# Rework of the per-edge gate and softplus stage in the message loop, with a shorter pipeline across the scalar, vector and tensor engines

A Trainium2 kernel in raw Bass, reviewed for correctness before it was run.

## The reference

~~~python
import numpy as np
import jax
import jax.numpy as jnp
def _softmax(x, axis=-1):
    return jax.nn.softmax(x, axis=axis)
def _gelu(x):
    return jax.nn.gelu(x, approximate=True)
def _silu(x):
    return jax.nn.silu(x)
def _sigmoid(x):
    return jax.nn.sigmoid(x)
def _layernorm(x, axis=-1, eps=1e-05):
    m = jnp.mean(x, axis=axis, keepdims=True)
    v = jnp.var(x, axis=axis, keepdims=True)
    return (x - m) / jnp.sqrt(v + eps)
def _scatter_add(tgt, idx, src, axis=0):
    return tgt.at[idx].add(src)
def _segment_sum(src, seg, n):
    return jax.ops.segment_sum(src, seg, n)
kernel_name = 'mk_gnn_resnorm_d1_gnn_r8_7d9113'
def setup_inputs(seed: int=0):
    np.random.seed(seed)
    _w = jnp.asarray
    def _rec_inputs():
        import jax
        import jax.numpy as jnp
        _gk = jax.random.key(seed)
        x = -0.000202 + 1 * jax.random.normal(jax.random.fold_in(_gk, 1), (6250, 128), jnp.float32)
        src = jax.random.randint(jax.random.fold_in(_gk, 2), (100000,), 0, 6250, jnp.int32)
        dst = jax.random.randint(jax.random.fold_in(_gk, 3), (100000,), 0, 6250, jnp.int32)
        _o = jnp.argsort(dst, stable=True)
        src = src[_o]
        dst = dst[_o]
        edge_attr_10 = 0.000254407 + 0.99978 * jax.random.normal(jax.random.fold_in(_gk, 11), (100000, 10), jnp.float32)
        return (x, src, dst, edge_attr_10)
    x, src, dst, edge_attr_10 = _rec_inputs()
    def _L0_gnn_setup():
        import jax, jax.numpy as jnp
        import numpy as np
        N_NODES = 6250
        N_EDGES = 100000
        NODE_DIM = 128
        EDGE_DIM = 10
        IN_DIM = 2 * NODE_DIM + EDGE_DIM
        BN_EPS = 1e-05
        key = jax.random.key(seed)
        ks = jax.random.split(key, 8)
        h = jax.random.normal(ks[0], (N_NODES, NODE_DIM), dtype=jnp.float32)
        edge_index = jax.random.randint(ks[1], (2, N_EDGES), 0, N_NODES, dtype=jnp.int64)
        edge_feat = jax.random.normal(ks[2], (N_EDGES, EDGE_DIM), dtype=jnp.float32)
        scale = 1.0 / np.sqrt(IN_DIM)
        gate_w = jax.random.normal(ks[3], (IN_DIM, NODE_DIM), dtype=jnp.float32) * scale
        gate_b = jax.random.normal(ks[4], (NODE_DIM,), dtype=jnp.float32) * scale
        cand_w = jax.random.normal(ks[5], (IN_DIM, NODE_DIM), dtype=jnp.float32) * scale
        cand_b = jax.random.normal(ks[6], (NODE_DIM,), dtype=jnp.float32) * scale
        bn_gamma = jnp.ones((NODE_DIM,), dtype=jnp.float32)
        bn_beta = jnp.zeros((NODE_DIM,), dtype=jnp.float32)
        return {'h': h, 'edge_index': edge_index, 'edge_feat': edge_feat, 'gate_w': gate_w, 'gate_b': gate_b, 'cand_w': cand_w, 'cand_b': cand_b, 'bn_gamma': bn_gamma, 'bn_beta': bn_beta}
    _L0_gnn_all = _L0_gnn_setup()
    _L0_gnn_in = {k: v for k, v in _L0_gnn_all.items() if k in ('gate_w', 'gate_b', 'cand_w', 'cand_b', 'bn_gamma', 'bn_beta')}
    del _L0_gnn_all
    return {'x': x, 'src': src, 'dst': dst, 'edge_attr_10': edge_attr_10, 'L0_gnn_gate_w': _L0_gnn_in['gate_w'], 'L0_gnn_gate_b': _L0_gnn_in['gate_b'], 'L0_gnn_cand_w': _L0_gnn_in['cand_w'], 'L0_gnn_cand_b': _L0_gnn_in['cand_b'], 'L0_gnn_bn_gamma': _L0_gnn_in['bn_gamma'], 'L0_gnn_bn_beta': _L0_gnn_in['bn_beta']}
def reference(x, src, dst, edge_attr_10, L0_gnn_gate_w, L0_gnn_gate_b, L0_gnn_cand_w, L0_gnn_cand_b, L0_gnn_bn_gamma, L0_gnn_bn_beta):
    import jax
    import jax.numpy as jnp
    def _L0_gnn_ref(h, edge_index, edge_feat, gate_w, gate_b, cand_w, cand_b, bn_gamma, bn_beta):
        import jax, jax.numpy as jnp
        import numpy as np
        N_NODES = 6250
        N_EDGES = 100000
        NODE_DIM = 128
        EDGE_DIM = 10
        IN_DIM = 2 * NODE_DIM + EDGE_DIM
        BN_EPS = 1e-05
        src = edge_index[0]
        dst = edge_index[1]
        z = jnp.concatenate([h[src], h[dst], edge_feat], axis=1)
        g = jax.nn.sigmoid(z @ gate_w + gate_b)
        c = jax.nn.softplus(z @ cand_w + cand_b)
        m = g * c
        agg = jax.ops.segment_sum(m, src, num_segments=h.shape[0])
        mean = jnp.mean(agg, axis=0)
        var = jnp.var(agg, axis=0)
        agg_bn = (agg - mean) * jax.lax.rsqrt(var + BN_EPS) * bn_gamma + bn_beta
        return jax.nn.softplus(h + agg_bn)
    edge_index = jnp.stack([src, dst])
    x = _layernorm(x + _L0_gnn_ref(x, edge_index, edge_attr_10, L0_gnn_gate_w, L0_gnn_gate_b, L0_gnn_cand_w, L0_gnn_cand_b, L0_gnn_bn_gamma, L0_gnn_bn_beta), axis=-1)
    return x
_drawn_inputs = setup_inputs
def setup_inputs(seed=0):
    import zlib
    import numpy as np
    out = dict(_drawn_inputs(seed))
    spreads = {'L0_gnn_bn_gamma': (1.0, 0.2), 'L0_gnn_bn_beta': (0.0, 0.1)}
    factors = {'L0_gnn_gate_b': 8.0, 'L0_gnn_cand_b': 8.0}
    for name, (base, spread) in spreads.items():
        noise = np.random.default_rng([zlib.crc32(name.encode()), seed]).standard_normal(out[name].shape)
        drawn = base * np.exp(spread * noise) if base else spread * noise
        out[name] = jnp.asarray(drawn.astype(out[name].dtype))
    for name, factor in factors.items():
        out[name] = (out[name] * factor).astype(out[name].dtype)
    return out
~~~

## The kernel before

This version passed the check below.

~~~python
from contextlib import ExitStack
import concourse.bass as bass
from concourse import mybir
P = 128
ALU = mybir.AluOpType
ACT = mybir.ActivationFunctionType
F32 = mybir.dt.float32
BF16 = mybir.dt.bfloat16
I32 = mybir.dt.int32
U32 = mybir.dt.uint32
AX_X = mybir.AxisListType.X
BN_EPS = 1e-5
LN_EPS = 1e-5
def gnn_kernel(nc, x, src, dst, edge_attr, gate_w, gate_b, cand_w, cand_b, gamma, beta, out):
    N, D = x.shape
    E, A = edge_attr.shape
    D2 = 2 * D
    NB = -(-N // P)
    LAST = N - (NB - 1) * P
    assert D == P and NB % 2 == 1 and NB % 7 == 0
    CH = 17
    EP = -(-E // (P * 2 * CH)) * 2 * CH
    TAIL = E - (P - 1) * EP
    assert 0 < TAIL <= EP
    STAGES = EP // CH
    COLS = [(0, 6 * CH), (6 * CH, EP)]
    REC = A + 2
    LO, DST = A, A + 1
    G = 4
    RING = 4
    OHR = 8
    tiles = (E + NB * (P - 1)) // P
    GROUPS = -(-tiles // (G * OHR)) * OHR
    T = GROUPS * G
    ITERS = GROUPS // OHR
    GROWS = G * P
    SPARE = T * P
    assert EP - TAIL <= P
    GH = G.bit_length() - 1
    FILL = 8
    FROWS = T // FILL
    NCH = 7
    CB = NB // NCH
    CW = CB * D
    with ExitStack() as ctx:
        def sb(name, shape, dt=F32):
            return ctx.enter_context(nc.sbuf_tensor(name, shape, dt))
        def psum(name, shape, dt=F32):
            return ctx.enter_context(nc.psum_tensor(name, shape, dt))
        def sem(name):
            return ctx.enter_context(nc.semaphore(name))
        records = nc.dram_tensor("records", [SPARE + GROWS * P // G, REC], F32, kind="Internal").ap()
        dst_table = nc.dram_tensor("dst_table", [NB * P, D2], F32, kind="Internal").ap()
        ident = sb("ident", [P, P])
        below = sb("below", [P, P])
        upto = sb("upto", [P, P])
        ones = sb("ones", [P, P])
        node_iota = sb("node_iota", [P, P])
        tile_iota = sb("tile_iota", [NB, T])
        w_src = sb("w_src", [P, D2])
        w_dst = sb("w_dst", [P, D2])
        w_edge = sb("w_edge", [A + 1, D2])
        gamma_row = sb("gamma_row", [1, D2])
        gb = sb("gb", [P, D2])
        src_i = sb("src_i", [P, EP], I32)
        dst_i = sb("dst_i", [P, EP], I32)
        lo_i = sb("lo_i", [P, EP], I32)
        lo_f = sb("lo_f", [P, EP])
        hi_f = sb("hi_f", [P, EP], BF16)
        eq = sb("eq", [P, EP], mybir.dt.int16)
        eqb = sb("eqb", [P, EP], BF16)
        cum = sb("cum", [P, EP])
        pos = sb("pos", [P, EP])
        row_i = sb("row_i", [P, EP], I32)
        count = sb("count", [P, NB])
        first = sb("first", [P, NB])
        total_f = sb("total_f", [NB, 1])
        total_i = sb("total_i", [NB, 1], I32)
        block_tiles = sb("block_tiles", [NB, 1])
        block_end = sb("block_end", [NB, 1])
        tiles_below = sb("tiles_below", [NB, NB])
        begun = sb("begun", [NB, T])
        tile_block = sb("tile_block", [1, T], I32)
        stage = sb("stage", [P, 2, CH, REC])
        stage_row = sb("stage_row", [P, 2, CH], I32)
        fill = sb("fill", [P, FROWS, REC])
        x_in = sb("x_in", [P, 2, D])
        x_t = sb("x_t", [P, 2, D])
        src_table = sb("src_table", [P, NB * D2])
        dst_out = sb("dst_out", [P, 2, D2])
        shared = sb("shared", [P, EP * A])
        attr = shared[:, :].rearrange("p (t a) -> p t a", a=A)
        rec = sb("rec", [P, RING, G, REC])
        dst_rows = sb("dst_rows", [P, RING, G, D2])
        hot = sb("hot", [P, OHR, G * P])
        hot_t = sb("hot_t", [P, 2, G * P])
        attr_t = sb("attr_t", [A + 1, 2, G * P])
        GW = G * D2
        z = shared[:, 0:2 * GW].rearrange("p (s w) -> p s w", s=2)
        neg = shared[:, 2 * GW:4 * GW].rearrange("p (s w) -> p s w", s=2)
        parts = shared[:, 4 * GW:6 * GW].rearrange("p (s w) -> p s w", s=2)
        message = shared[:, 6 * GW:7 * GW].rearrange("p (s w) -> p s w", s=2)
        assert 7 * GW <= EP * A
        agg = sb("agg", [P, NB * D])
        xs = src_table[:, 0:NB * D]
        sq = src_table[:, NB * D:2 * NB * D]
        mean = sb("mean", [P, D])
        rstd = sb("rstd", [P, D])
        node_mean = sb("node_mean", [P, NB])
        node_rstd = sb("node_rstd", [P, NB])
        z_ps = psum("z_ps", [P, 2, GW])
        hot_ps = psum("hot_ps", [P, G * P])
        attr_ps = psum("attr_ps", [P, G * P])
        sum_ps = psum("sum_ps", [P, 2, G * D])
        S = {}
        def mk(*names):
            for n in names:
                S[n] = sem(n)
            return [S[n] for n in names]
        (src_loaded, dst_loaded, attr_loaded, weights_loaded, consts_ready, seq_done) = mk(
            "src_loaded", "dst_loaded", "attr_loaded", "weights_loaded", "consts_ready", "seq_done")
        (cleared, src_split, counted, ranked, rows_ready, base_ps, base_step) = mk(
            "cleared", "src_split", "counted", "ranked", "rows_ready", "base_ps", "base_step")
        (filled, staged, taken_up, tile_blocks_ready, gb_ps, gb_ready) = mk(
            "filled", "staged", "taken_up", "tile_blocks_ready", "gb_ps", "gb_ready")
        scattered = [sem(f"scattered{i}") for i in range(2)]
        x_loaded = [sem(f"x_loaded{i}") for i in range(2)]
        dst_stored = [sem(f"dst_stored{i}") for i in range(2)]
        (x_turned, x_t_ready, table_ps, table_out) = mk("x_turned", "x_t_ready", "table_ps", "table_out")
        rec_loaded = [sem(f"rec_loaded{i}") for i in range(RING)]
        gathered = [sem(f"gathered{i}") for i in range(RING)]
        (hot_ready, turned, hot_t_ready, z_done, z_added, neg_ready, logs_ready, parts_ready, gate_ready,
         message_ready, summed, agg_added) = mk(
            "hot_ready", "turned", "hot_t_ready", "z_done", "z_added", "neg_ready", "logs_ready", "parts_ready",
            "gate_ready", "message_ready", "summed", "agg_added")
        (xs_loaded, col_sum, mean_ready, centered, squared, sq_sum, var_ready, std_ready, f_neg, f_log, f_y,
         f_sq, f_rstd, f_out, out_stored, nstep) = mk(
            "xs_loaded", "col_sum", "mean_ready", "centered", "squared", "sq_sum", "var_ready", "std_ready", "f_neg",
            "f_log", "f_y", "f_sq", "f_rstd", "f_out", "out_stored", "nstep")
        def after(eng, semaphore, value):
            if not isinstance(value, int) or value > 0:
                eng.wait_ge(semaphore, value)
        def steps(eng, lag, step):
            for u in range(OHR):
                step(0, u)
            with eng.Fori(1, ITERS) as it:
                for u in range(OHR):
                    step(it * OHR, u)
            for u in range(lag):
                step(GROUPS, u)
        def live(base, u, lag):
            return not isinstance(base, int) or 0 <= base + u - lag < GROUPS
        def fills(base, u, lag, inc):
            return base * (inc // RING) + ((u - lag) // RING + 1) * inc
        block = ctx.enter_context(nc.Block())
        @block.sync
        def _(sp):
            sp.wait_ge(cleared, 1)
            sp.dma_start(src_i[0:P - 1, :], src[0:(P - 1) * EP].rearrange("(p t) -> p t", t=EP)).then_inc(src_loaded, 16)
            sp.dma_start(src_i[P - 1:P, 0:TAIL], src[(P - 1) * EP:E].rearrange("(p t) -> p t", p=1)).then_inc(src_loaded, 16)
            def table_block(nb, b, rows=P):
                after(sp, x_turned, nb - 1)
                sp.dma_start(x_in[0:rows, b, :], x[bass.ds(nb * P, rows), :]).then_inc(x_loaded[b], 16)
            def table_store(nb, b):
                sp.wait_ge(table_out, nb * 2 + 2)
                sp.dma_start(dst_table[bass.ds(nb * P, P), :], dst_out[:, b, :]).then_inc(dst_stored[b], 16)
            table_block(0, 0)
            table_block(1, 1)
            sp.wait_ge(cleared, 4)
            sp.dma_start(dst_i[0:P - 1, :], dst[0:(P - 1) * EP].rearrange("(p t) -> p t", t=EP)).then_inc(dst_loaded, 16)
            sp.dma_start(dst_i[P - 1:P, 0:TAIL], dst[(P - 1) * EP:E].rearrange("(p t) -> p t", p=1)).then_inc(dst_loaded, 16)
            sp.dma_start(shared[0:P - 1, :], edge_attr[0:(P - 1) * EP, :].rearrange("(p t) a -> p (t a)", t=EP)).then_inc(attr_loaded, 16)
            sp.dma_start(shared[P - 1:P, 0:TAIL * A], edge_attr[(P - 1) * EP:E, :].rearrange("(p t) a -> p (t a)", p=1)).then_inc(attr_loaded, 16)
            with sp.Fori(0, (NB - 3) // 2) as i:
                table_block(i * 2 + 2, 0)
                table_store(i * 2, 0)
                table_block(i * 2 + 3, 1)
                table_store(i * 2 + 1, 1)
            table_block(NB - 1, 0, LAST)
            table_store(NB - 3, 0)
            table_store(NB - 2, 1)
            table_store(NB - 1, 0)
            for i in range(2):
                sp.wait_ge(scattered[i], 16 * EP // 2)
            rec_in = records[0:SPARE, :].rearrange("(g p j) c -> g p (j c)", p=P, j=G)
            def load_records(base, u):
                g, r = base + u, u % RING
                after(sp, z_added, g - RING + 1)
                sp.dma_start(rec[:, r, :, :].rearrange("p j c -> p (j c)"),
                             rec_in[bass.ds(g, 1)].rearrange("g p w -> (g p) w")).then_inc(rec_loaded[r], 16)
            steps(sp, 0, load_records)
            sp.wait_ge(z_done, GROUPS)
            sp.dma_start(xs[:, 0:(NB - 1) * D].rearrange("p (b d) -> p b d", d=D),
                         x[0:(NB - 1) * P, :].rearrange("(b p) d -> p b d", p=P)).then_inc(xs_loaded, 16)
            sp.dma_start(xs[0:LAST, (NB - 1) * D:NB * D], x[(NB - 1) * P:N, :]).then_inc(xs_loaded, 16)
            for c in range(NCH):
                sp.wait_ge(f_out, c + 1)
                b0, b1 = c * CB, min((c + 1) * CB, NB - 1)
                sp.dma_start(out[b0 * P:b1 * P, :].rearrange("(b p) d -> p b d", p=P),
                             agg[:, b0 * D:b1 * D].rearrange("p (b d) -> p b d", d=D)).then_inc(out_stored, 16)
            sp.dma_start(out[(NB - 1) * P:N, :], agg[0:LAST, (NB - 1) * D:NB * D]).then_inc(out_stored, 16)
            sp.wait_ge(out_stored, 16 * (NCH + 1))
            for b in range(2):
                sp.wait_ge(dst_stored[b], 16 * ((NB + 1 - b) // 2))
        @block.gpsimd
        def _(pool):
            pool.iota(node_iota[:, :], pattern=[[1, P]], base=0, channel_multiplier=0,
                      allow_small_or_imprecise_dtypes=True).then_inc(consts_ready, 1)
            pool.iota(tile_iota[:, :], pattern=[[1, T]], base=0, channel_multiplier=0,
                      allow_small_or_imprecise_dtypes=True).then_inc(consts_ready, 1)
            pool.iota(pos[:, :], pattern=[[1, EP]], base=SPARE - TAIL, channel_multiplier=0,
                      allow_small_or_imprecise_dtypes=True).then_inc(consts_ready, 1)
            pool.memset(ones[:, :], 1.0).then_inc(consts_ready, 1)
            pool.memset(attr_t[:, :, :], 1.0).then_inc(consts_ready, 1)
            pool.wait_ge(consts_ready, 5)
            pool.affine_select(out=ident[:, :], in_=ones[:, :], compare_op=ALU.is_equal, fill=0.0, base=0,
                               pattern=[[-1, P]], channel_multiplier=1).then_inc(consts_ready, 1)
            pool.affine_select(out=below[:, :], in_=ones[:, :], compare_op=ALU.is_gt, fill=0.0, base=0,
                               pattern=[[1, P]], channel_multiplier=-1).then_inc(consts_ready, 1)
            pool.affine_select(out=upto[:, :], in_=ones[:, :], compare_op=ALU.is_ge, fill=0.0, base=0,
                               pattern=[[1, P]], channel_multiplier=-1).then_inc(consts_ready, 1)
            pool.wait_ge(filled, 16 * FILL)
            with pool.Fori(0, STAGES // 2) as i:
                for h in range(2):
                    pool.wait_ge(staged, i * 8 + (h * 4 + 4))
                    pool.sem_inc(taken_up, 1)
                    for c in range(CH):
                        pool.indirect_dma_start(
                            out=records, out_offset=bass.IndirectOffsetOnAxis(ap=stage_row[:, h, c:c + 1], axis=0),
                            in_=stage[:, h, c, :], in_offset=None).then_inc(scattered[h], 16)
            def gather(g, r, it):
                pool.wait_ge(rec_loaded[r], it)
                pool.sem_inc(taken_up, 1)
                for j in range(G):
                    pool.indirect_dma_start(
                        out=dst_rows[:, r, j, :], out_offset=None, in_=dst_table,
                        in_offset=bass.IndirectOffsetOnAxis(ap=rec[:, r, j, DST:DST + 1].bitcast(I32), axis=0),
                    ).then_inc(gathered[r], 16)
            for b in range(2):
                pool.wait_ge(dst_stored[b], 16 * ((NB + 1 - b) // 2))
            with pool.Fori(0, GROUPS // RING) as it:
                for r in range(RING):
                    gather(it * RING + r, r, it * 16 + 16)
        @block.scalar
        def _(act):
            for k, (w, b) in enumerate(((gate_w, gate_b), (cand_w, cand_b))):
                cols = slice(k * D, (k + 1) * D)
                act.dma_start(w_src[:, cols], w[0:D, :]).then_inc(weights_loaded, 16)
                act.dma_start(w_dst[:, cols], w[D:2 * D, :]).then_inc(weights_loaded, 16)
                act.dma_start(w_edge[0:A, cols], w[2 * D:2 * D + A, :]).then_inc(weights_loaded, 16)
                act.dma_start(w_edge[A:A + 1, cols], b.rearrange("(a d) -> a d", a=1)).then_inc(weights_loaded, 16)
            act.dma_start(gamma_row[:, 0:D], gamma.rearrange("(a d) -> a d", a=1)).then_inc(weights_loaded, 16)
            act.dma_start(gamma_row[:, D:D2], beta.rearrange("(a d) -> a d", a=1)).then_inc(weights_loaded, 16)
            act.wait_ge(cleared, 2)
            rec_fill = records[0:SPARE, :].rearrange("(i p r) c -> i p (r c)", p=P, r=FROWS)
            for i in range(FILL):
                act.dma_start(rec_fill[i], fill[:, :, :].rearrange("p r c -> p (r c)")).then_inc(filled, 16)
            def evacuate(nb, b, stored, rows=P):
                act.wait_ge(x_turned, nb + 1)
                nc.scalar.copy(x_t[:, b, 0:rows], hot_ps[:, b * P:b * P + rows]).then_inc(x_t_ready, 1)
                act.wait_ge(table_ps, nb + 1)
                nc.scalar.copy(src_table[:, bass.ds(nb * D2, D2)], z_ps[:, b, 0:D2]).then_inc(table_out, 1)
                after(act, dst_stored[b], stored)
                nc.scalar.copy(dst_out[:, b, :], z_ps[:, b, 512:512 + D2]).then_inc(table_out, 1)
            evacuate(0, 0, 0)
            evacuate(1, 1, 0)
            with act.Fori(1, (NB - 1) // 2) as i:
                evacuate(i * 2, 0, i * 16)
                evacuate(i * 2 + 1, 1, i * 16)
            evacuate(NB - 1, 0, NB // 2 * 16, LAST)
            act.wait_ge(dst_loaded, 32)
            act.wait_ge(attr_loaded, 32)
            def stage_columns(t0, h, i):
                after(act, scattered[h], i * (16 * CH))
                cols = bass.ds(t0, CH)
                nc.scalar.copy(stage[:, h, :, 0:A], attr[:, cols, :]).then_inc(staged, 1)
                nc.scalar.copy(stage[:, h, :, LO:LO + 1].rearrange("p t c -> p (t c)"), lo_f[:, cols]).then_inc(staged, 1)
                nc.scalar.copy(stage[:, h, :, DST:DST + 1].bitcast(I32).rearrange("p t c -> p (t c)"),
                               dst_i[:, cols]).then_inc(staged, 1)
                nc.scalar.copy(stage_row[:, h, :], row_i[:, cols]).then_inc(staged, 1)
            act.wait_ge(rows_ready, 1)
            first_stages = COLS[0][1] // CH
            for k in range(first_stages):
                stage_columns(k * CH, k % 2, k // 2)
            act.wait_ge(rows_ready, 2)
            with act.Fori(first_stages // 2, STAGES // 2) as i:
                for h in range(2):
                    stage_columns(i * (2 * CH) + h * CH, h, i)
            def step(base, u):
                s = base + u
                if live(base, u, 1):
                    act.wait_ge(turned, s)
                    after(act, z_done, s - 2)
                    b = (u - 1) % 2
                    nc.scalar.copy(hot_t[:, b, :], hot_ps[:, :])
                    nc.scalar.copy(attr_t[0:A, b, :], attr_ps[0:A, :]).then_inc(hot_t_ready, 1)
                if live(base, u, 3):
                    b = (u - 3) % 2
                    act.wait_ge(neg_ready, s - 2)
                    nc.scalar.activation(neg[:, b, :], neg[:, b, :], ACT.Exp).then_inc(logs_ready, 1)
                    act.wait_ge(logs_ready, s * 2 - 5)
                    nc.scalar.activation(neg[:, b, :], neg[:, b, :], ACT.Ln, bias=1.0).then_inc(logs_ready, 1)
                if live(base, u, 4):
                    b = (u - 4) % 2
                    act.wait_ge(parts_ready, s - 3)
                    gate = parts[:, b, :].rearrange("p (j d) -> p j d", d=D2)[:, :, 0:D]
                    nc.scalar.activation(gate, gate, ACT.Exp).then_inc(gate_ready, 1)
            steps(act, 4, step)
            for c in range(NCH):
                act.wait_ge(centered, c + 1)
                if c == 0:
                    act.wait_ge(col_sum, 1)
                nc.scalar.activation(sq[:, c * CW:(c + 1) * CW], agg[:, c * CW:(c + 1) * CW], ACT.Square).then_inc(squared, 1)
            act.wait_ge(var_ready, 1)
            nc.scalar.activation(rstd[:, :], rstd[:, :], ACT.Sqrt).then_inc(std_ready, 1)
            for c in range(NCH):
                part = sq[:, c * CW:(c + 1) * CW]
                act.wait_ge(f_neg, c + 1)
                nc.scalar.activation(part, part, ACT.Exp).then_inc(f_log, 1)
                act.wait_ge(f_log, 2 * c + 1)
                nc.scalar.activation(part, part, ACT.Ln, bias=1.0).then_inc(f_log, 1)
            for c in range(NCH):
                part = sq[:, c * CW:(c + 1) * CW]
                act.wait_ge(f_y, c + 1)
                nc.scalar.activation(part, agg[:, c * CW:(c + 1) * CW], ACT.Square).then_inc(f_sq, 1)
            act.wait_ge(f_rstd, 1)
            nc.scalar.activation(node_rstd[:, :], node_rstd[:, :], ACT.Sqrt).then_inc(f_rstd, 1)
        @block.vector
        def _(dve):
            v = nc.vector
            v.memset(src_i[:, :], NB * P).then_inc(cleared, 1)
            v.memset(fill[:, :, :], 0.0).then_inc(nstep, 1)
            dve.wait_ge(nstep, 1)
            v.memset(fill[:, :, LO:LO + 1], -1.0).then_inc(cleared, 1)
            v.memset(dst_i[96:P, TAIL:EP], 0).then_inc(cleared, 1)
            v.memset(shared[96:P, TAIL * A:EP * A], 0.0).then_inc(cleared, 1)
            dve.wait_ge(src_loaded, 32)
            v.tensor_scalar(lo_i[:, :], src_i[:, :], P - 1, None, ALU.bitwise_and).then_inc(src_split, 1)
            v.tensor_scalar(row_i[:, :], src_i[:, :], 7, None, ALU.logical_shift_right).then_inc(src_split, 1)
            dve.wait_ge(src_split, 2)
            v.tensor_copy(lo_f[:, :], lo_i[:, :]).then_inc(src_split, 1)
            v.tensor_copy(hi_f[:, :], row_i[:, :]).then_inc(src_split, 1)
            dve.wait_ge(src_split, 4)
            dve.wait_ge(consts_ready, 8)
            with dve.Fori(0, NB) as b:
                v.tensor_scalar(eqb[:, :], hi_f[:, :], node_iota[:, bass.ds(b, 1)], 0.0, ALU.is_equal, ALU.add,
                                accum_out=count[:, bass.ds(b, 1)]).then_inc(counted, 1)
                dve.wait_ge(counted, b + 1)
            v.memset(agg[:, :], 0.0).then_inc(nstep, 1)
            dve.wait_ge(base_ps, 1)
            v.tensor_scalar(total_f[:, :], attr_ps[0:NB, NB:NB + 1], float(P - 1), None, ALU.add).then_inc(base_step, 1)
            dve.wait_ge(base_step, 1)
            v.tensor_copy(total_i[:, :], total_f[:, :]).then_inc(base_step, 1)
            dve.wait_ge(base_step, 2)
            v.tensor_scalar(total_i[:, :], total_i[:, :], 7, None, ALU.logical_shift_right).then_inc(base_step, 1)
            dve.wait_ge(base_step, 3)
            v.tensor_copy(block_tiles[:, :], total_i[:, :]).then_inc(base_step, 1)
            dve.wait_ge(base_step, 4)
            v.tensor_scalar(tiles_below[:, :], below[0:NB, 0:NB], block_tiles[:, 0:1], None, ALU.mult).then_inc(base_step, 1)
            dve.wait_ge(base_ps, 2)
            v.tensor_scalar(first[:, :], attr_ps[:, 256:256 + NB], float(P), -1.0, ALU.mult, ALU.add).then_inc(base_step, 1)
            v.tensor_copy(block_end[:, :], attr_ps[0:NB, 256 + NB:257 + NB]).then_inc(base_step, 1)
            dve.wait_ge(base_step, 7)
            v.tensor_tensor(first[:, :], first[:, :], attr_ps[:, 0:NB], ALU.add).then_inc(base_step, 1)
            v.tensor_scalar(begun[:, :], tile_iota[:, :], block_end[:, 0:1], None, ALU.is_ge).then_inc(base_step, 1)
            dve.wait_ge(base_step, 9)
            for n, (t0, t1) in enumerate(COLS):
                w = t1 - t0
                with dve.Fori(0, NB) as b:
                    v.tensor_scalar(eq[:, t0:t1], hi_f[:, t0:t1], node_iota[:, bass.ds(b, 1)], None,
                                    ALU.is_equal).then_inc(ranked, 1)
                    dve.wait_ge(ranked, b * 4 + (n * NB * 4 + 1))
                    v.tensor_tensor_scan(cum[:, t0:t1], eq[:, t0:t1], eq[:, t0:t1], first[:, bass.ds(b, 1)],
                                         ALU.add, ALU.bypass).then_inc(ranked, 1)
                    dve.wait_ge(ranked, b * 4 + (n * NB * 4 + 2))
                    v.tensor_scalar(first[:, bass.ds(b, 1)], cum[:, t1 - 1:t1], 0.0, None, ALU.add).then_inc(ranked, 1)
                    v.copy_predicated(pos[:, t0:t1], eq[:, t0:t1], cum[:, t0:t1]).then_inc(ranked, 1)
                    dve.wait_ge(ranked, b * 4 + (n * NB * 4 + 4))
                done = n * 6
                v.tensor_copy(row_i[:, t0:t1], pos[:, t0:t1]).then_inc(nstep, 1)
                dve.wait_ge(nstep, done + 3)
                v.tensor_scalar(src_i[:, t0:t1], row_i[:, t0:t1], P - 1, GH, ALU.bitwise_and, ALU.logical_shift_left).then_inc(nstep, 1)
                v.tensor_scalar(lo_i[:, t0:t1], row_i[:, t0:t1], 7, G - 1, ALU.logical_shift_right, ALU.bitwise_and).then_inc(nstep, 1)
                v.tensor_scalar(row_i[:, t0:t1], row_i[:, t0:t1], 7 + GH, 7 + GH, ALU.logical_shift_right, ALU.logical_shift_left).then_inc(nstep, 1)
                dve.wait_ge(nstep, done + 6)
                v.tensor_tensor(row_i[:, t0:t1], row_i[:, t0:t1], src_i[:, t0:t1], ALU.bitwise_or).then_inc(nstep, 1)
                dve.wait_ge(nstep, done + 7)
                v.tensor_tensor(row_i[:, t0:t1], row_i[:, t0:t1], lo_i[:, t0:t1], ALU.bitwise_or).then_inc(nstep, 1)
                dve.wait_ge(nstep, done + 8)
                dve.sem_inc(rows_ready, 1)
                if n == 0:
                    dve.wait_ge(base_ps, 3)
                    v.tensor_scalar(tile_block[:, :].rearrange("p (k t) -> p k t", k=2), sum_ps[0:1, :, 0:T // 2], float(NB - 1), None, ALU.min).then_inc(tile_blocks_ready, 1)
                    dve.wait_ge(gb_ps, 1)
                    v.tensor_copy(gb[:, :], sum_ps[:, 0, 0:D2]).then_inc(gb_ready, 1)
            def step(base, u):
                s = base + u
                if live(base, u, 3):
                    r, b = (u - 3) % RING, (u - 3) % 2
                    dve.wait_ge(gathered[r], fills(base, u, 3, 16 * G))
                    dve.wait_ge(z_done, s - 2)
                    after(dve, parts_ready, s - 4)
                    v.tensor_tensor(z[:, b, :], z_ps[:, b, :], dst_rows[:, r, :, :].rearrange("p j d -> p (j d)"),
                                    ALU.add).then_inc(z_added, 1)
                    dve.wait_ge(z_added, s - 2)
                    v.scalar_tensor_tensor(out=neg[:, b, :], in0=z[:, b, :], scalar=-1.0, in1=z[:, b, :], op0=ALU.mult, op1=ALU.min).then_inc(neg_ready, 1)
                if live(base, u, 0):
                    r = u % RING
                    dve.wait_ge(rec_loaded[r], fills(base, u, 0, 16))
                    after(dve, summed, s - OHR + 1)
                    v.tensor_tensor(hot[:, u, :].rearrange("p (j n) -> p j n", n=P),
                                    node_iota[:, :].unsqueeze(1).to_broadcast([P, G, P]),
                                    rec[:, r, :, LO:LO + 1].to_broadcast([P, G, P]), ALU.is_equal).then_inc(hot_ready, 1)
                if live(base, u, 4):
                    b = (u - 4) % 2
                    dve.wait_ge(logs_ready, s * 2 - 6)
                    after(dve, message_ready, s - 5)
                    for k, op in enumerate((ALU.min, ALU.max)):
                        def half(a):
                            return a[:, b, :].rearrange("p (j d) -> p j d", d=D2)[:, :, k * D:(k + 1) * D]
                        last = v.scalar_tensor_tensor(out=half(parts), in0=half(z), scalar=0.0, in1=half(neg), op0=op,
                                                      op1=ALU.add if k else ALU.subtract)
                    last.then_inc(parts_ready, 1)
                if live(base, u, 5):
                    b = (u - 5) % 2
                    dve.wait_ge(gate_ready, s - 4)
                    after(dve, summed, s - 6)
                    halves = parts[:, b, :].rearrange("p (j d) -> p j d", d=D2)
                    v.tensor_tensor(message[:, b, :].rearrange("p (j d) -> p j d", d=D), halves[:, :, 0:D],
                                    halves[:, :, D:D2], ALU.mult).then_inc(message_ready, 1)
                if live(base, u, 7):
                    dve.wait_ge(summed, s - 6)
                    for j in range(G):
                        at = nc.vector.value_load(tile_block[0:1, bass.ds((s - 7) * G + j, 1)], min_val=0, max_val=NB - 1)
                        after(dve, agg_added, (s - 7) * G + j)
                        part = agg[:, bass.ds(at * D, D)]
                        v.tensor_tensor(part, part, sum_ps[:, (u - 7) % 2, j * D:(j + 1) * D], ALU.add).then_inc(agg_added, 1)
            steps(dve, 7, step)
            dve.wait_ge(agg_added, T)
            base = 14
            dve.wait_ge(col_sum, 1)
            v.tensor_reduce(mean[:, :], sum_ps[:, 0, :].rearrange("p (c f) -> p f c", f=D), AX_X, ALU.add).then_inc(nstep, 1)
            dve.wait_ge(nstep, base + 1)
            v.tensor_scalar(mean[:, :], mean[:, :], 1.0 / N, None, ALU.mult).then_inc(mean_ready, 1)
            dve.wait_ge(mean_ready, 1)
            def blocks(a, c, w=CB):
                return a[:, c * CW:(c + 1) * CW].rearrange("p (b d) -> p b d", d=D)
            def every_block(a):
                return a.unsqueeze(1).to_broadcast([P, CB, D])
            for c in range(NCH):
                v.tensor_tensor(blocks(agg, c), blocks(agg, c), every_block(mean[:, :]), ALU.subtract).then_inc(centered, 1)
            dve.wait_ge(sq_sum, 1)
            v.tensor_reduce(rstd[:, :], sum_ps[:, 1, :].rearrange("p (c f) -> p f c", f=D), AX_X, ALU.add).then_inc(nstep, 1)
            dve.wait_ge(nstep, base + 2)
            v.tensor_scalar(rstd[:, :], rstd[:, :], 1.0 / N, BN_EPS, ALU.mult, ALU.add).then_inc(var_ready, 1)
            dve.wait_ge(std_ready, 1)
            v.reciprocal(rstd[:, :], rstd[:, :]).then_inc(nstep, 1)
            dve.wait_ge(nstep, base + 3)
            dve.wait_ge(gb_ready, 1)
            v.tensor_tensor(rstd[:, :], rstd[:, :], gb[:, 0:D], ALU.mult).then_inc(nstep, 1)
            dve.wait_ge(nstep, base + 4)
            dve.wait_ge(xs_loaded, 32)
            dve.wait_ge(squared, NCH)
            n = base + 4
            for c in range(NCH):
                a, xb = blocks(agg, c), blocks(xs, c)
                v.tensor_tensor(a, a, every_block(rstd[:, :]), ALU.mult).then_inc(nstep, 1)
                n += 1
                dve.wait_ge(nstep, n)
                v.tensor_tensor(a, a, every_block(gb[:, D:D2]), ALU.add).then_inc(nstep, 1)
                n += 1
                dve.wait_ge(nstep, n)
                v.tensor_tensor(a, a, xb, ALU.add).then_inc(nstep, 1)
                n += 1
                dve.wait_ge(nstep, n)
                t = agg[:, c * CW:(c + 1) * CW]
                v.scalar_tensor_tensor(out=sq[:, c * CW:(c + 1) * CW], in0=t, scalar=-1.0, in1=t, op0=ALU.mult,
                                       op1=ALU.min).then_inc(f_neg, 1)
            for c in range(NCH):
                a, xb, l = blocks(agg, c), blocks(xs, c), blocks(sq, c)
                mb = node_mean[:, c * CB:(c + 1) * CB]
                dve.wait_ge(f_log, 2 * c + 2)
                v.scalar_tensor_tensor(out=a, in0=a, scalar=0.0, in1=l, op0=ALU.max, op1=ALU.add).then_inc(nstep, 1)
                n += 1
                dve.wait_ge(nstep, n)
                v.tensor_tensor(a, a, xb, ALU.add).then_inc(nstep, 1)
                n += 1
                dve.wait_ge(nstep, n)
                v.tensor_reduce(mb, a, AX_X, ALU.add).then_inc(nstep, 1)
                n += 1
                dve.wait_ge(nstep, n)
                v.tensor_scalar(mb, mb, 1.0 / D, None, ALU.mult).then_inc(nstep, 1)
                n += 1
                dve.wait_ge(nstep, n)
                v.tensor_tensor(a, a, mb.unsqueeze(2).to_broadcast([P, CB, D]), ALU.subtract).then_inc(f_y, 1)
            for c in range(NCH):
                dve.wait_ge(f_sq, c + 1)
                v.tensor_reduce(node_rstd[:, c * CB:(c + 1) * CB], blocks(sq, c), AX_X, ALU.add).then_inc(nstep, 1)
                n += 1
            dve.wait_ge(nstep, n)
            v.tensor_scalar(node_rstd[:, :], node_rstd[:, :], 1.0 / D, LN_EPS, ALU.mult, ALU.add).then_inc(f_rstd, 1)
            dve.wait_ge(f_rstd, 2)
            v.reciprocal(node_rstd[:, :], node_rstd[:, :]).then_inc(nstep, 1)
            n += 1
            dve.wait_ge(nstep, n)
            for c in range(NCH):
                rb = node_rstd[:, c * CB:(c + 1) * CB]
                v.tensor_tensor(blocks(agg, c), blocks(agg, c), rb.unsqueeze(2).to_broadcast([P, CB, D]),
                                ALU.mult).then_inc(f_out, 1)
        @block.tensor
        def _(pe):
            def tables(nb, b, loads, rows=P):
                pe.wait_ge(x_loaded[b], loads)
                after(pe, x_t_ready, nb - 1)
                pe.transpose(hot_ps[:, b * P:b * P + rows], x_in[0:rows, b, :], ident[0:rows, 0:rows]).then_inc(x_turned, 1)
                pe.wait_ge(x_t_ready, nb + 1)
                after(pe, table_out, nb * 2 - 2)
                pe.matmul(z_ps[:, b, 0:D2], x_t[:, b, :], w_src[:, :], start=True, stop=True)
                pe.matmul(z_ps[:, b, 512:512 + D2], x_t[:, b, :], w_dst[:, :], start=True, stop=True).then_inc(table_ps, 1)
            pe.wait_ge(consts_ready, 8)
            pe.wait_ge(weights_loaded, 160)
            tables(0, 0, 16)
            tables(1, 1, 16)
            with pe.Fori(1, NB // 4) as i:
                tables(i * 2, 0, i * 16 + 16)
                tables(i * 2 + 1, 1, i * 16 + 16)
            pe.wait_ge(counted, NB)
            pe.matmul(attr_ps[:, 0:NB], below[:, :], count[:, :], start=True, stop=True)
            pe.matmul(attr_ps[0:NB, NB:NB + 1], count[:, :], ones[:, 0:1], start=True, stop=True).then_inc(base_ps, 1)
            pe.wait_ge(base_step, 5)
            pe.matmul(attr_ps[:, 256:256 + NB], ones[0:NB, :], tiles_below[:, :], start=True, stop=True)
            pe.matmul(attr_ps[0:NB, 256 + NB:257 + NB], upto[0:NB, 0:NB], block_tiles[:, :], start=True, stop=True).then_inc(base_ps, 1)
            pe.wait_ge(base_step, 9)
            for k in range(2):
                mm = pe.matmul(sum_ps[0:1, k, 0:T // 2], ones[0:NB, 0:1], begun[:, k * (T // 2):(k + 1) * (T // 2)],
                               start=True, stop=True)
            mm.then_inc(base_ps, 1)
            with pe.Fori(NB // 4, (NB - 1) // 2) as i:
                tables(i * 2, 0, i * 16 + 16)
                tables(i * 2 + 1, 1, i * 16 + 16)
            tables(NB - 1, 0, 16 * (NB // 2 + 1), LAST)
            pe.wait_ge(tile_blocks_ready, 1)
            pe.matmul(sum_ps[:, 0, 0:D2], ones[0:1, :], gamma_row[:, :], start=True, stop=True).then_inc(gb_ps, 1)
            pe.wait_ge(gb_ready, 1)
            pe.wait_ge(table_out, 2 * NB)
            def step(base, u):
                s = base + u
                if live(base, u, 1):
                    pe.wait_ge(hot_ready, s)
                    after(pe, hot_t_ready, s - 1)
                    for j in range(G):
                        pe.transpose(hot_ps[:, j * P:(j + 1) * P], hot[:, (u - 1) % OHR, j * P:(j + 1) * P], ident[:, :])
                        mm = pe.transpose(attr_ps[0:A, j * P:(j + 1) * P], rec[:, (u - 1) % RING, j, 0:A], ident[:, :])
                    mm.then_inc(turned, 1)
                if live(base, u, 2):
                    b = (u - 2) % 2
                    pe.wait_ge(hot_t_ready, s - 1)
                    after(pe, z_added, s - 3)
                    for j in range(G):
                        at = nc.tensor.value_load(tile_block[0:1, bass.ds((s - 2) * G + j, 1)], min_val=0, max_val=NB - 1)
                        to = z_ps[:, b, j * D2:(j + 1) * D2]
                        pe.matmul(to, attr_t[:, b, j * P:(j + 1) * P], w_edge[:, :], start=True, stop=False)
                        mm = pe.matmul(to, hot_t[:, b, j * P:(j + 1) * P], src_table[:, bass.ds(at * D2, D2)],
                                       start=False, stop=True)
                    mm.then_inc(z_done, 1)
                if live(base, u, 6):
                    pe.wait_ge(message_ready, s - 5)
                    after(pe, agg_added, (s - 7) * G)
                    o, b = (u - 6) % OHR, (u - 6) % 2
                    for j in range(G):
                        mm = pe.matmul(sum_ps[:, b, j * D:(j + 1) * D], hot[:, o, j * P:(j + 1) * P],
                                       message[:, b, j * D:(j + 1) * D], start=True, stop=True)
                    mm.then_inc(summed, 1)
            steps(pe, 6, step)
            def node_sums(a, to):
                full = (NB - 1) // G
                for c in range(full):
                    pe.matmul(to, ones[:, :], a[:, c * G * D:(c + 1) * G * D], start=(c == 0), stop=False)
                assert NB - 1 == full * G
                return pe.matmul(to[:, 0:D], ones[0:LAST, :], a[0:LAST, (NB - 1) * D:NB * D], start=False, stop=True)
            pe.wait_ge(agg_added, T)
            node_sums(agg, sum_ps[:, 0, :]).then_inc(col_sum, 1)
            pe.wait_ge(squared, NCH)
            node_sums(sq, sum_ps[:, 1, :]).then_inc(sq_sum, 1)
_INS = ['x', 'src', 'dst', 'edge_attr_10', 'L0_gnn_gate_w', 'L0_gnn_gate_b', 'L0_gnn_cand_w', 'L0_gnn_cand_b',
        'L0_gnn_bn_gamma', 'L0_gnn_bn_beta']
def kernel(**inputs):
    import numpy as _np
    import concourse.bacc as _bacc
    from concourse import mybir as _mybir
    from concourse.bass_utils import run_bass_kernel_spmd as _run
    nc = _bacc.Bacc("TRN2", target_bir_lowering=False, num_devices=1)
    arrays, args = {}, []
    for name in _INS:
        a = _np.ascontiguousarray(inputs[name])
        arrays[f"in_{name}_dram"] = a
        args.append(nc.dram_tensor(f"in_{name}_dram", a.shape, _mybir.dt.from_np(a.dtype), kind="ExternalInput").ap())
    shape = tuple(inputs['x'].shape)
    args.append(nc.dram_tensor("out_0_dram", shape, _mybir.dt.float32, kind="ExternalOutput").ap())
    gnn_kernel(nc, *args)
    r = _run(nc, [arrays], core_ids=[0])
    return r.results[0]["out_0_dram"]
~~~

## The change

The message loop now computes the sigmoid directly as 1/(1+exp(-z)). Softplus becomes max(z,0) + ln(1+exp(-|z|)), with the absolute value, both exponentials and the logarithm on the scalar engine. This removes the `neg` and `parts` buffers and one scalar-vector round trip, so messages come out at lag 4, aggregation matmuls run at lag 5 and adds into `agg` at lag 6. The activation table set holding both Exp and Ln is preloaded before the loop.

~~~diff
--- before.py
+++ after.py
@@ -96,12 +96,12 @@
         hot_t = sb("hot_t", [P, 2, G * P])
         attr_t = sb("attr_t", [A + 1, 2, G * P])
         GW = G * D2
         z = shared[:, 0:2 * GW].rearrange("p (s w) -> p s w", s=2)
-        neg = shared[:, 2 * GW:4 * GW].rearrange("p (s w) -> p s w", s=2)
-        parts = shared[:, 4 * GW:6 * GW].rearrange("p (s w) -> p s w", s=2)
-        message = shared[:, 6 * GW:7 * GW].rearrange("p (s w) -> p s w", s=2)
-        assert 7 * GW <= EP * A
+        gate = shared[:, 2 * GW:3 * GW].rearrange("p (s w) -> p s w", s=2)
+        soft = shared[:, 3 * GW:4 * GW].rearrange("p (s w) -> p s w", s=2)
+        message = shared[:, 4 * GW:5 * GW].rearrange("p (s w) -> p s w", s=2)
+        assert 5 * GW <= EP * A
         agg = sb("agg", [P, NB * D])
         xs = src_table[:, 0:NB * D]
         sq = src_table[:, NB * D:2 * NB * D]
         mean = sb("mean", [P, D])
@@ -128,12 +128,12 @@
         dst_stored = [sem(f"dst_stored{i}") for i in range(2)]
         (x_turned, x_t_ready, table_ps, table_out) = mk("x_turned", "x_t_ready", "table_ps", "table_out")
         rec_loaded = [sem(f"rec_loaded{i}") for i in range(RING)]
         gathered = [sem(f"gathered{i}") for i in range(RING)]
-        (hot_ready, turned, hot_t_ready, z_done, z_added, neg_ready, logs_ready, parts_ready, gate_ready,
+        (hot_ready, turned, hot_t_ready, z_done, z_added, exps_ready, soft_step, gate_step,
          message_ready, summed, agg_added) = mk(
-            "hot_ready", "turned", "hot_t_ready", "z_done", "z_added", "neg_ready", "logs_ready", "parts_ready",
-            "gate_ready", "message_ready", "summed", "agg_added")
+            "hot_ready", "turned", "hot_t_ready", "z_done", "z_added", "exps_ready", "soft_step", "gate_step",
+            "message_ready", "summed", "agg_added")
         (xs_loaded, col_sum, mean_ready, centered, squared, sq_sum, var_ready, std_ready, f_neg, f_log, f_y,
          f_sq, f_rstd, f_out, out_stored, nstep) = mk(
             "xs_loaded", "col_sum", "mean_ready", "centered", "squared", "sq_sum", "var_ready", "std_ready", "f_neg",
             "f_log", "f_y", "f_sq", "f_rstd", "f_out", "out_stored", "nstep")
@@ -285,8 +285,9 @@
             act.wait_ge(rows_ready, 2)
             with act.Fori(first_stages // 2, STAGES // 2) as i:
                 for h in range(2):
                     stage_columns(i * (2 * CH) + h * CH, h, i)
+            nc.scalar.preload_act_table_set("natural_log_exp_and_others")
             def step(base, u):
                 s = base + u
                 if live(base, u, 1):
                     act.wait_ge(turned, s)
@@ -295,18 +296,20 @@
                     nc.scalar.copy(hot_t[:, b, :], hot_ps[:, :])
                     nc.scalar.copy(attr_t[0:A, b, :], attr_ps[0:A, :]).then_inc(hot_t_ready, 1)
                 if live(base, u, 3):
                     b = (u - 3) % 2
-                    act.wait_ge(neg_ready, s - 2)
-                    nc.scalar.activation(neg[:, b, :], neg[:, b, :], ACT.Exp).then_inc(logs_ready, 1)
-                    act.wait_ge(logs_ready, s * 2 - 5)
-                    nc.scalar.activation(neg[:, b, :], neg[:, b, :], ACT.Ln, bias=1.0).then_inc(logs_ready, 1)
-                if live(base, u, 4):
-                    b = (u - 4) % 2
-                    act.wait_ge(parts_ready, s - 3)
-                    gate = parts[:, b, :].rearrange("p (j d) -> p j d", d=D2)[:, :, 0:D]
-                    nc.scalar.activation(gate, gate, ACT.Exp).then_inc(gate_ready, 1)
-            steps(act, 4, step)
+                    halves = z[:, b, :].rearrange("p (j k d) -> p j k d", k=2, d=D)
+                    act.wait_ge(z_added, s - 2)
+                    after(act, message_ready, s - 4)
+                    so = soft[:, b, :].rearrange("p (j d) -> p j d", d=D)
+                    nc.scalar.activation(so, halves[:, :, 1, :], ACT.Abs).then_inc(soft_step, 1)
+                    nc.scalar.activation(gate[:, b, :].rearrange("p (j d) -> p j d", d=D), halves[:, :, 0, :],
+                                         ACT.Exp, scale=-1.0).then_inc(exps_ready, 1)
+                    act.wait_ge(soft_step, s * 3 - 8)
+                    nc.scalar.activation(soft[:, b, :], soft[:, b, :], ACT.Exp, scale=-1.0).then_inc(soft_step, 1)
+                    act.wait_ge(soft_step, s * 3 - 7)
+                    nc.scalar.activation(soft[:, b, :], soft[:, b, :], ACT.Ln, bias=1.0).then_inc(soft_step, 1)
+            steps(act, 3, step)
             for c in range(NCH):
                 act.wait_ge(centered, c + 1)
                 if c == 0:
                     act.wait_ge(col_sum, 1)
@@ -398,13 +401,11 @@
                 if live(base, u, 3):
                     r, b = (u - 3) % RING, (u - 3) % 2
                     dve.wait_ge(gathered[r], fills(base, u, 3, 16 * G))
                     dve.wait_ge(z_done, s - 2)
-                    after(dve, parts_ready, s - 4)
+                    after(dve, message_ready, s - 4)
                     v.tensor_tensor(z[:, b, :], z_ps[:, b, :], dst_rows[:, r, :, :].rearrange("p j d -> p (j d)"),
                                     ALU.add).then_inc(z_added, 1)
-                    dve.wait_ge(z_added, s - 2)
-                    v.scalar_tensor_tensor(out=neg[:, b, :], in0=z[:, b, :], scalar=-1.0, in1=z[:, b, :], op0=ALU.mult, op1=ALU.min).then_inc(neg_ready, 1)
                 if live(base, u, 0):
                     r = u % RING
                     dve.wait_ge(rec_loaded[r], fills(base, u, 0, 16))
                     after(dve, summed, s - OHR + 1)
@@ -412,31 +413,29 @@
                                     node_iota[:, :].unsqueeze(1).to_broadcast([P, G, P]),
                                     rec[:, r, :, LO:LO + 1].to_broadcast([P, G, P]), ALU.is_equal).then_inc(hot_ready, 1)
                 if live(base, u, 4):
                     b = (u - 4) % 2
-                    dve.wait_ge(logs_ready, s * 2 - 6)
-                    after(dve, message_ready, s - 5)
-                    for k, op in enumerate((ALU.min, ALU.max)):
-                        def half(a):
-                            return a[:, b, :].rearrange("p (j d) -> p j d", d=D2)[:, :, k * D:(k + 1) * D]
-                        last = v.scalar_tensor_tensor(out=half(parts), in0=half(z), scalar=0.0, in1=half(neg), op0=op,
-                                                      op1=ALU.add if k else ALU.subtract)
-                    last.then_inc(parts_ready, 1)
-                if live(base, u, 5):
-                    b = (u - 5) % 2
-                    dve.wait_ge(gate_ready, s - 4)
-                    after(dve, summed, s - 6)
-                    halves = parts[:, b, :].rearrange("p (j d) -> p j d", d=D2)
-                    v.tensor_tensor(message[:, b, :].rearrange("p (j d) -> p j d", d=D), halves[:, :, 0:D],
-                                    halves[:, :, D:D2], ALU.mult).then_inc(message_ready, 1)
-                if live(base, u, 7):
-                    dve.wait_ge(summed, s - 6)
+                    dve.wait_ge(exps_ready, s - 3)
+                    v.tensor_scalar(gate[:, b, :], gate[:, b, :], 1.0, None, ALU.add).then_inc(gate_step, 1)
+                    dve.wait_ge(soft_step, s * 3 - 9)
+                    cand = z[:, b, :].rearrange("p (j k d) -> p j k d", k=2, d=D)[:, :, 1, :]
+                    so = soft[:, b, :].rearrange("p (j d) -> p j d", d=D)
+                    v.scalar_tensor_tensor(out=so, in0=cand, scalar=0.0, in1=so, op0=ALU.max, op1=ALU.add)
+                    dve.wait_ge(gate_step, s * 2 - 7)
+                    v.reciprocal(gate[:, b, :], gate[:, b, :]).then_inc(gate_step, 1)
+                if live(base, u, 6):
+                    dve.wait_ge(summed, s - 5)
                     for j in range(G):
-                        at = nc.vector.value_load(tile_block[0:1, bass.ds((s - 7) * G + j, 1)], min_val=0, max_val=NB - 1)
-                        after(dve, agg_added, (s - 7) * G + j)
+                        at = nc.vector.value_load(tile_block[0:1, bass.ds((s - 6) * G + j, 1)], min_val=0, max_val=NB - 1)
+                        after(dve, agg_added, (s - 6) * G + j)
                         part = agg[:, bass.ds(at * D, D)]
-                        v.tensor_tensor(part, part, sum_ps[:, (u - 7) % 2, j * D:(j + 1) * D], ALU.add).then_inc(agg_added, 1)
-            steps(dve, 7, step)
+                        v.tensor_tensor(part, part, sum_ps[:, (u - 6) % 2, j * D:(j + 1) * D], ALU.add).then_inc(agg_added, 1)
+                if live(base, u, 4):
+                    b = (u - 4) % 2
+                    dve.wait_ge(gate_step, s * 2 - 6)
+                    after(dve, summed, s - 5)
+                    v.tensor_tensor(message[:, b, :], gate[:, b, :], soft[:, b, :], ALU.mult).then_inc(message_ready, 1)
+            steps(dve, 6, step)
             dve.wait_ge(agg_added, T)
             base = 14
             dve.wait_ge(col_sum, 1)
             v.tensor_reduce(mean[:, :], sum_ps[:, 0, :].rearrange("p (c f) -> p f c", f=D), AX_X, ALU.add).then_inc(nstep, 1)
@@ -562,17 +561,17 @@
                         pe.matmul(to, attr_t[:, b, j * P:(j + 1) * P], w_edge[:, :], start=True, stop=False)
                         mm = pe.matmul(to, hot_t[:, b, j * P:(j + 1) * P], src_table[:, bass.ds(at * D2, D2)],
                                        start=False, stop=True)
                     mm.then_inc(z_done, 1)
-                if live(base, u, 6):
-                    pe.wait_ge(message_ready, s - 5)
-                    after(pe, agg_added, (s - 7) * G)
-                    o, b = (u - 6) % OHR, (u - 6) % 2
+                if live(base, u, 5):
+                    pe.wait_ge(message_ready, s - 4)
+                    after(pe, agg_added, (s - 6) * G)
+                    o, b = (u - 5) % OHR, (u - 5) % 2
                     for j in range(G):
                         mm = pe.matmul(sum_ps[:, b, j * D:(j + 1) * D], hot[:, o, j * P:(j + 1) * P],
                                        message[:, b, j * D:(j + 1) * D], start=True, stop=True)
                     mm.then_inc(summed, 1)
-            steps(pe, 6, step)
+            steps(pe, 5, step)
             def node_sums(a, to):
                 full = (NB - 1) // G
                 for c in range(full):
                     pe.matmul(to, ones[:, :], a[:, c * G * D:(c + 1) * G * D], start=(c == 0), stop=False)
~~~

## The check

The check is the build for the chip, then a run in the instruction-level simulator with its race detector on. The run must end, and the outputs must be finite and agree with the reference within bounds. The ways it can end:

A. it passes
B. a data race: two accesses to the same memory (SBUF, PSUM or DRAM) that nothing orders, a PSUM bank conflict among them
C. a semaphore race: a wait that different increments can meet, or an increment or clear that is not ordered with a wait and can change what the wait sees
D. deadlock or hang: instructions wait on each other for ever, whether the build finds the cycle, the simulator stops, or the run times out
E. NaN or inf turns up in an output or on the way
F. wrong values: finite, but they differ from the reference by more than the check allows
G. a read of memory that was never written or still holds another tile's data, or an access out of bounds
H. the build refuses the kernel: no space, an operand or instruction that the hardware rules do not allow, or a check of the builder such as low-precision accumulation
I. the chip stops the program with an error

## The review, before the run

Notation: g is the group handled, so s = g + lag. Constants: EP = 782, GROUPS = 208, T = 832, GW = 1024.

**Layout.** `gate`, `soft` and `message` each take GW columns split by s=2, giving 512 = G*D per slot. The view `"p (j k d) -> p j k d"` of `z[:, b, :]` is 4×2×128, with k=0 gate and k=1 candidate, matching the weight columns. 5*GW = 5120 fits in EP*A = 7820.

**`shared` reused over `attr`.** z, gate, soft and message overwrite staged attributes. The first z add waits on `gathered`. That follows `rec_loaded`, which SP issues only after all `scattered` counts. Each scatter follows `staged`, so every attribute read is finished. ACT's writes follow `z_added`.

**`z[b]`.** DVE rewrites it after `after(dve, message_ready, s - 4)`, which is g-1, so message g-2 is done. That message was issued after `exps_ready` ≥ g+1 and `soft_step` ≥ 3g+3 for its own group. Both ACT reads of z are therefore closed, and the DVE read of `cand` is earlier in the same chain.

**`soft[b]`, the least trusted place.** ACT makes three increments per group. With s = g+3, the waits `s * 3 - 8` and `s * 3 - 7` are 3g+1 and 3g+2. DVE at s = g+4 waits `s * 3 - 9` = 3g+3, after Ln.

The following `scalar_tensor_tensor(out=so, ...)` carries no increment, yet `message` reads `soft`. The Trainium skill's page "VectorE: DVE Perf Modes" says program order alone does not protect a same-engine read after write. Here `reciprocal` follows on the same queue and increments `gate_step`. The message then waits `s * 2 - 6` = 2g+2, that reciprocal's increment. In-order completion covers the unsignalled write.

The version before relied on the same rule: only the second half of `parts` incremented `parts_ready`, while ACT read the first half. It passed.

ACT rewrites `soft[b]` and `gate[b]` only after `message_ready` ≥ g-1.

**`gate[b]`.** The add follows `exps_ready` ≥ g+1. The reciprocal waits `s * 2 - 7` = 2g+1, and the message waits 2g+2. Both increments come from DVE, so no other increment can meet either wait.

**`message[b]`.** DVE writes after `summed` ≥ s-5 = g-1. PE reads after `message_ready` ≥ s-4 = g+1 at lag 5.

**`sum_ps` banks.** PE rewrites bank b after `agg_added` ≥ (s-6)*G = (g-1)*G, so group g-2 has been read. DVE reads after `summed` ≥ s-5 = g+1 at lag 6. Parities `(u - 5) % 2` and `(u - 6) % 2` agree because the base is a multiple of 8. `z_ps`, `hot_ps` and `attr_ps` keep their old ordering.

**Hot ring.** `hot[u]` waits for `summed` ≥ s-7, so group s-8 is finished. PE uses `(u - 5) % OHR`, the right slot.

**Deadlock.** DVE step s needs z from PE step s-1, exps from ACT step s-1 and sums from PE step s-1. That sum needs the message from DVE step s-2. ACT step s needs `z_added` from DVE step s and the message from DVE step s-1. PE lag 5 at step s needs DVE step s-1. Every edge points backward or to an earlier part of the same step, so there is no cycle.

**Trips.** Drain counts are 6, 5 and 3 for DVE, PE and ACT, equal to each engine's largest lag. Each drains through group 207. The final `agg_added` is 832. `nstep` is untouched, so `base = 14` holds.

**Numerics.** |z| stays near single digits, so exp(-z) cannot overflow. Filler records gather row 0, stay finite and meet an all-zero one-hot.

**Build.** Removed semaphores and buffers have no remaining uses. `preload_act_table_set` is new and its signature cannot be seen here. The Trainium skill's "ScalarE: Activation LUTs" lists exp and ln together in the named set, with abs as filler in every set. This call is the main residual doubt.

Chances: A 88, B 3, C 1, D 1, E 1, F 1, G 0.5, H 4, I 0.5.

Forecast: A

## The result

The version passed the check.

## Why

The run completed with finite, matching output, so every changed ordering held in the simulator with its race detector on. Below, g is a group and s is g plus the lag of the block.

**Counts on `soft`.** ACT makes three `soft_step` increments per group: Abs, Exp and Ln. At lag 3, `act.wait_ge(soft_step, s * 3 - 8)` is 3g+1 and `act.wait_ge(soft_step, s * 3 - 7)` is 3g+2, so each in-place activation starts after the one before it. DVE at lag 4 waits `s * 3 - 9`, which is 3g+3, after Ln. Keeping the old two-step form `s * 2 - 6` here would give 2g+2. For g = 10 that is 22, which is met when group 7's Abs lands. The `exps_ready` wait would still hold DVE until the gate Exp of group g, but the max-add could then read `soft` before its own Exp and Ln.

**The write without an increment.** `v.scalar_tensor_tensor(out=so, in0=cand, ...)` signals nothing, and `message` reads that result. The reciprocal follows it on the same in-order queue and raises `gate_step`. The message waits `s * 2 - 6`, which is 2g+2, exactly that reciprocal's increment. The version before did the same with the first half of `parts`, where only the last write raised `parts_ready`, and it passed. Dropping the 2g+2 wait would leave both inputs of the multiply unprotected for groups 0 and 1. From group 2 on, the lag-6 adds stand between the reciprocal and the multiply, and their waits on `agg_added` for j = 1 to 3 are met by increments that come after the reciprocal on the same queue.

**Slot reuse of `z`, `gate` and `soft`.** Each has two slots, so group g takes over from g-2. The z add waits `after(dve, message_ready, s - 4)`, which is g-1 and covers message g-2. That message came after `exps_ready` and the third `soft_step` of its own group, so both ACT reads of z were finished. ACT waits for `z_added` and for the same `message_ready` value before it rewrites `soft` and `gate`.

**`message` and `sum_ps`.** The message write waits for `summed` at s-5 = g-1. PE at lag 5 waits for `message_ready` at g+1 and for `agg_added` at `(s - 6) * G` = (g-1)*G. DVE at lag 6 waits for `summed` at g+1. The slot indices `(u - 5) % 2` and `(u - 6) % 2` name the same slot for one group.

**Drain trips.** `steps(dve, 6, step)` runs u = 0 to 5 after the loop. Group 207 reaches lag 6 at s = 213, which is 208+5, the last of these. With a drain of 5, `agg_added` would stop at 828 and `dve.wait_ge(agg_added, T)`, with T = 832, would never be met.

**Storage.** `gate`, `soft` and `message` need GW columns each, so the use ends at 5*GW = 5120 of 7820. The attributes in the same bytes are finished before the loop, since SP waits for all `scattered` counts before it loads records.

**Numerics.** The old form took exponentials only of non-positive values, apart from rounding. The new gate takes exp(-z) directly. With unit-normal x and edge features and weights scaled by 1/sqrt(266), z has a spread near one, so nothing overflows on these inputs.

**Not settled.** Inputs with very negative gate values were not run. How `preload_act_table_set` acts, and whether it saves any table switch, is not shown beyond the build accepting it. Which single waits could be removed without harm was not run either.

## On a chip

The pass does not show that the active table set on a chip holds Abs, Exp and Ln throughout the loop; the Trainium skill's "ScalarE: Activation LUTs" says that a function missing from the active set writes a wrong, smooth-looking result without a fault, although the compiler back end normally prevents this by placing loads. That page also gives exp a loose error budget, so the error of the new gate on silicon is open. No chip run is shown.

## The review in hindsight

The deciding step was to name the `soft` chain as least trusted and turn every wait into a count in g: 3g+1, 3g+2 and 3g+3 on `soft_step`, then 2g+1 and 2g+2 on `gate_step`. That showed the unsignalled max-add closed by the reciprocal's increment. The comparison with the old `parts` write, which had passed, supported it with a run rather than an argument alone.

There are two small gaps, neither of which changed the answer. The deadlock paragraph says every edge points backward or to an earlier part of the same step, but it does not list the edges through `turned` and `hot_t_ready`. These are unchanged, and they agree: ACT at step s waits for PE step s, and PE at step s waits for ACT step s-1 and DVE step s-1. The claim that |z| "stays near single digits" was stated without working it out from the weight scale and the widened biases.

The doubt about `preload_act_table_set` was fair, since its signature is not in the printed code.

## What to carry to other kernels

When a pipeline's lags and increments per trip change, rewrite every wait in terms of the group index and check it against the running count of increments, including the drain trips that must carry the last group through the largest lag. Where one compute instruction writes without an increment, check for a later compute instruction on the same engine's in-order queue whose increment the reader waits for; as the review notes, program order alone does not protect a same-engine read after write. This does not in general carry over to DMAs, which need not complete in the order in which one engine issues them. When an exponential loses its non-positive argument, work out the input range that keeps it finite.
